# A change to a kernel

A Trainium2 kernel in raw Bass. Each change is traced through the code before it is run; then its result is given, and at the end why.

## The inputs

From the reference program:

~~~python
kernel_name = 'mk_gnn_preln_d4_gnn_r8_8a9d0d'
~~~

The reference program's inputs, by name, type and shape:

~~~text
x: float32 [6250, 128]
src: int32 [106250]
dst: int32 [106250]
edge_attr_128: float32 [106250, 128]
L0_gnn_g_token: float32 [1, 128]
L0_gnn_Wg_in_w: float32 [128, 128]
L0_gnn_Wg_in_b: float32 [128]
L0_gnn_ln1_g: float32 [128]
L0_gnn_ln1_b: float32 [128]
L0_gnn_eps: float32 []
L0_gnn_msg_w: float32 [128, 128]
L0_gnn_msg_b: float32 [128]
L0_gnn_lin_w: float32 [128, 128]
L0_gnn_lin_b: float32 [128]
L0_gnn_ln2_g: float32 [128]
L0_gnn_ln2_b: float32 [128]
L0_gnn_Wq: float32 [128, 64]
L0_gnn_Wk: float32 [128, 64]
L0_gnn_Wphi: float32 [64]
L0_gnn_Wy_w: float32 [128, 128]
L0_gnn_Wy_b: float32 [128]
L0_gnn_We_w: float32 [64, 128]
L0_gnn_We_b: float32 [128]
L0_gnn_ln3_g: float32 [128]
L0_gnn_ln3_b: float32 [128]
L0_gnn_ffn_w1: float32 [128, 256]
L0_gnn_ffn_b1: float32 [256]
L0_gnn_ffn_w2: float32 [256, 128]
L0_gnn_ffn_b2: float32 [128]
L1_gnn_u: float32 [64, 128]
L1_gnn_W0: float32 [128, 384]
L1_gnn_b0: float32 [128]
L1_gnn_W1: float32 [128, 128]
L1_gnn_b1: float32 [128]
L1_gnn_W2: float32 [128, 128]
L1_gnn_b2: float32 [128]
L1_gnn_g0: float32 [128]
L1_gnn_bt0: float32 [128]
L1_gnn_g1: float32 [128]
L1_gnn_bt1: float32 [128]
L1_gnn_g2: float32 [128]
L1_gnn_bt2: float32 [128]
L2_gnn_W_self: float32 [128, 128]
L2_gnn_W_inter: float32 [128, 128]
L3_gnn_W_msg: float32 [128, 128]
L3_gnn_b_msg: float32 [128]
L3_gnn_w_ih: float32 [384, 128]
L3_gnn_w_hh: float32 [384, 128]
L3_gnn_b_ih: float32 [384]
L3_gnn_b_hh: float32 [384]
L3_gnn_ln_gamma: float32 [128]
L3_gnn_ln_beta: float32 [128]
~~~

## The kernel

This version passes the check below. Parts that the changes do not touch are left out, as marked.

~~~python
import math
from contextlib import ExitStack
import concourse.bass as bass
from concourse import mybir
F32 = mybir.dt.float32
I32 = mybir.dt.int32
BF16 = mybir.dt.bfloat16
ALU = mybir.AluOpType
ACT = mybir.ActivationFunctionType
AX = mybir.AxisListType
P = 128
D = 128
N = 6250
E = 106250
NB = -(-N // P)
# ... lines 16 to 20 left out
EJ = E // P
ER = E - EJ * P
EC = EJ + 1
BT = 10
RING = 2 * BT
CHUNKS = -(-(E // P + NB) // RING) * RING
TURNS = CHUNKS // RING
BATCHES = CHUNKS // BT
BSTRIDE = 12
# ... lines 30 to 33 left out
PAY = D + 3
ROW = D + PAY
# ... lines 36 to 61 left out
for _n, _w in (("ident", P), ("strict", P), ("ones", P), ("iota", 2 * P), ("before", NB), ("upto", NB),
               ("blocks", NB), ("starts", NB), ("part", 1), ("gbase", P // 4)):
# ... lines 64 to 83 left out
def gnn_kernel(nc, x, src, dst, edge_attr, chunk_numbers, const, weights, rows, out):
    ctx = ExitStack()
    with ctx:
# ... lines 87 to 105 left out
        arena = sb("arena", [P, RING * ROW + 2 * (BT * P + 64) + BT * P + GB * KY + 2 * BT * ATTN + NB * ATTN])
        A_OH = RING * ROW
# ... lines 108 to 111 left out
        ring = arena[:, 0:A_OH].rearrange("p (k w) -> p k w", w=ROW)
# ... lines 113 to 118 left out
        onehot = oh_f[:, 0:RING * P].rearrange("p (k s) -> p k s", k=RING)
        identb = sb("identb", [P, P], BF16)
        meta_s = sb("meta_s", [P, CHUNKS + 2 * BT, 2])
# ... lines 122 to 126 left out
        ends = meta_s[:, 0:EC, :]
        blk_s = sb("blk_s", [1, BATCHES * BSTRIDE], I32)
# ... lines 129 to 155 left out
        ps = ctx.enter_context(nc.psum_tensor("ps", [P, 8 * 512], F32))
        def c_(n, lo=0, hi=None):
            a, w = CONST[n]
            return cst[:, a + lo:a + (w if hi is None else hi)]
# ... lines 160 to 165 left out
        def over(v, n):
            return v.unsqueeze(1).to_broadcast([P, n, v.shape[1]])
        def along(v, w):
            return v.unsqueeze(2).to_broadcast([P, v.shape[1], w])
# ... lines 170 to 227 left out
        HW_ = 3 * D + 2
        hspw = arena[:, A_OH:A_OH + NB * HW_ // 2].bitcast(BF16).rearrange("p (b w) -> p b w", w=HW_)
        hsp = hspw[:, :, 0:3 * D].rearrange("p b (s d) -> p b s d", d=D)
# ... lines 231 to 237 left out
        arows = [ring[:, 0:BT, :], ring[:, BT:RING, :], behind]
# ... lines 239 to 250 left out
        MCOL = 7 * 512
        iota_ps = ps[:, MCOL:MCOL + 2 * P]
# ... lines 253 to 274 left out
        s_pay = [sem(f"s_pay{i}") for i in range(2)]
        s_oh = [sem(f"s_oh{i}") for i in range(2)]
# ... lines 277 to 287 left out
        class Chain:
# ... lines 289 to 295 left out
            def loop(self, turn, per):
                self.turn, self.per, self.first = turn, per, self.n
            def end(self, turns):
                assert self.n - self.first == self.per, (self.n - self.first, self.per)
                self.turn = None
                self.n = self.first + self.per * turns
# ... lines 302 to 304 left out
        SCAT_TURNS = EJ // RING
        SCAT_LEFT = EJ - SCAT_TURNS * RING
# ... lines 307 to 311 left out
        def columns_done(slot):
            return SCAT_TURNS + (slot <= SCAT_LEFT)
        def row_base(slot, n):
            if slot >= RING:
                uses = -(-(PADS - (slot - RING)) // BT) + (0 if n < 2 else len(range(2, BATCHES, ADEEP)))
# ... lines 317 to 320 left out
        def free(eng, n, bt, deep=2):
            eng.wait_ge(S["s_ps"], bt * BT + (PS0[n] + RING - (deep - 1) * BT))
        def product(n, bt, k):
            return bt * BT + (PS0[n] + RING + k + 1)
        IDX0 = [2 * SCAT_TURNS + 2]
# ... lines 326 to 332 left out
        def _(sp):
# ... lines 334 to 344 left out
            for h in range(2):
                sp.dma_start(ring[:, h * BT:(h + 1) * BT, D:2 * D], ea[:, h * BT:(h + 1) * BT, :])\
                    .then_inc(s_pay[h], 16)
# ... lines 348 to 350 left out
            with sp.Fori(1, SCAT_TURNS) as turn:
                for h in range(2):
                    for k in range(BT):
                        sp.wait_ge(s_row[h * BT + k], turn * 16)
                    sp.dma_start(ring[:, h * BT:(h + 1) * BT, D:2 * D],
                                 ea[:, bass.ds(turn * RING + h * BT, BT), :]).then_inc(s_pay[h], 16)
            for k in range(BT):
                sp.wait_ge(s_row[k], SCAT_TURNS * 16)
            sp.dma_start(ring[:, 0:BT, D:2 * D], ea[:, SCAT_TURNS * RING:EJ, :]).then_inc(s_pay[0], 16)
            sp.wait_ge(s_row[BT], SCAT_TURNS * 16)
            sp.dma_start(ring[0:ER, BT, D:2 * D], edge_attr[EJ * P:E, :]).then_inc(s_pay[1], 16)
# ... lines 362 to 368 left out
            with sp.Fori(0, TURNS) as turn:
                for h in range(2):
                    free(sp, 0, turn * 2 + h)
                    sp.dma_start(ring[:, h * BT:(h + 1) * BT, D:ROW],
                                 pl[:, bass.ds(turn * RING + h * BT, BT), :]).then_inc(s_pay[h], 16)
# ... lines 374 to 408 left out
        def _(pool):
            def batch(n, bt, lot, table, width, count=BT, deep=2):
# ... lines 411 to 413 left out
                for k in range(lot, lot + count):
                    if k == lot + BT // 2:
                        free(pool, n, bt, deep)
                        hold(pool)
                    to = ring[:, k, 0:width] if k < RING else arows[2][:, k - RING, 0:width]
# ... lines 419 to 421 left out
            def general(n, table, nodes_, at_least):
                w = pool.alloc_register(f"pool_wide{n}")
                pool.load([w], wide[0:1, 0:1])
                with pool.If_ne(w, 0):
                    pool.wait_ge(*at_least)
                    with pool.Fori(0, EC) as c:
# ... lines 428 to 432 left out
                        pool.indirect_dma_start(
                            out=ring[:, 0, 0:D], out_offset=None, in_=table,
# ... lines 435 to 446 left out
            def meta(turn, h, count=BT):
                at_ = turn * RING + h * BT
                pool.tensor_copy(ring[:, h * BT:h * BT + count, 2 * D + 1:ROW], ends[:, bass.ds(at_, count), :])
                pool.tensor_copy(sidx[:, h * BT:h * BT + count], pos[:, bass.ds(at_, count)]).then_inc(S["s_idx"], 1)
            def scatter(turn, h, after=BT, first=False):
                pool.wait_ge(s_pay[h], turn * 16 + 16)
                pool.wait_ge(S["s_idx"], turn * 2 + h + 1)
                hold(pool)
                for k in range(BT):
# ... lines 456 to 461 left out
                    pool.indirect_dma_start(
                        out=payload,
                        out_offset=bass.IndirectOffsetOnAxis(ap=sidx[:, h * BT + k:h * BT + k + 1], axis=0),
                        in_=ring[:, h * BT + k, D:ROW], in_offset=None).then_inc(s_row[h * BT + k], 16)
# ... lines 466 to 485 left out
            turns(SEGS[2][0] // RING - 1, SCAT_TURNS)
            scatter(SCAT_TURNS, 0, 1)
            pool.wait_ge(s_pay[1], SCAT_TURNS * 16 + 16)
            pool.wait_ge(S["s_idx"], 2 * SCAT_TURNS + 2)
            pool.indirect_dma_start(
                out=payload, out_offset=bass.IndirectOffsetOnAxis(ap=sidx[0:ER, BT:BT + 1], axis=0),
                in_=ring[0:ER, BT, D:ROW], in_offset=None).then_inc(s_row[BT], 16)
# ... lines 493 to 499 left out
            with pool.Fori(0, BATCHES // ADEEP) as turn:
                for h in range(ADEEP):
                    batch(1, turn * ADEEP + h, h * BT, ky_table, KY, deep=ADEEP)
            assert BATCHES % ADEEP == 1
            batch(1, BATCHES - 1, 0, ky_table, KY, deep=ADEEP)
# ... lines 505 to 511 left out
        def _(dve):
            chain = Chain(dve, dve_step)
            v = nc.vector
            def bucket():
                dve.wait_ge(s_keys, 32)
                chain(v.tensor_scalar(hi_i, key_i, 7, None, ALU.arith_shift_right))
                chain(v.tensor_scalar(lo_i, key_i, P - 1, None, ALU.bitwise_and))
                v.tensor_copy(ends[:, :, 0], lo_i)
                v.tensor_copy(ends[:, :, 1], oth_i)
                chain(v.tensor_copy(hi, hi_i))
                chain(v.memset(pos, 0.0))
                a = CONST["blocks"][0]
                spare = (*spares, *spares, masks[0].bitcast(F32))
                dve.sem_inc(S["k_cnt"], 2)
                with dve.Fori(0, NB // 7) as b7:
                    for j in range(7):
                        dve.wait_ge(S["k_cnt"], b7 * 7 + (j + 1))
                        v.tensor_scalar(spare[j], hi, cst[:, bass.ds(b7 * 7 + (a + j), 1)], 0.0, ALU.is_equal, ALU.add,
                                        accum_out=cnt[:, bass.ds(b7 * 7 + j, 1)]).then_inc(S["k_cnt"], 1)
                dve.wait_ge(S["k_cnt"], NB + 2)
                v.memset(st[:, 0:1], 0.0).then_inc(S["k_counts"], 1)
                dve.wait_ge(S["k_sums"], 1)
                chain(v.tensor_scalar(chint[0:NB, 0:1], psC[0:NB, 0:1], float(P - 1), None, ALU.add))
                chain(v.tensor_scalar(chint[0:NB, 1:2], chint[0:NB, 0:1], 7, None, ALU.arith_shift_right))
                chain(v.tensor_scalar(chcol[0:NB, 0:1], chint[0:NB, 1:2], 1.0, None, ALU.max))
                v.tensor_scalar(chb[0:NB, :], c_("ones")[0:NB, :], chcol[0:NB, 0:1], float(P), ALU.mult, ALU.mult)\
                    .then_inc(S["k_counts"], 1)
                dve.wait_ge(S["k_sums"], 2)
                chain(v.tensor_scalar(tm1[:, :], psC[:, 64:64 + NB], 1.0, None, ALU.subtract))
                chain(v.tensor_copy(endt[:, :], psC[:, 128:128 + NB]))
                chain(v.tensor_copy(chcol[0:NB, 1:2], psC[0:NB, 256:257]))
                v.tensor_scalar(ge, chunks[0:NB, :], chcol[0:NB, 1:2], None, ALU.is_ge)\
                    .then_inc(S["k_counts"], 1)
                chain(v.tensor_scalar(tt[:, :], psC[:, 192:192 + NB], c_("part"), None, ALU.add))
                chain(v.tensor_tensor(cnt[:, :], tt[:, :], endt[:, :], ALU.is_ge))
                v.scalar_tensor_tensor(padidx[:, 0:NB], cnt[:, :], FAR, tt[:, :], ALU.mult, ALU.add)\
                    .then_inc(S["pad_ready"], 1)
                dve.wait_ge(S["k_sums"], 3)
                chain(v.tensor_scalar(
                    blk_s[0:1, :].rearrange("p (b s) -> p b s", s=BSTRIDE)[:, :, 0:BT],
                    psA[0:1, 0:CHUNKS].rearrange("p (b k) -> p b k", k=BT), float(NB - 1), None, ALU.min))
                chain(v.tensor_copy(hi_ps, hi))
                def ranks(n, lo, hi_):
                    w = hi_ - lo
                    mask = [m_[:, 0:w] for m_ in masks]
                    csum = [c__[:, 0:w] for c__ in csum_ps]
                    to = pos[:, lo:hi_]
                    base = n * SEGN
                    def block_mask(b, i):
                        return v.tensor_scalar(mask[i], hi_ps[:, lo:hi_], cst[:, bass.ds(b + a, 1)], None, ALU.is_equal)
                    def block_count(b, i):
                        return v.tensor_tensor_scan(csum[i], one_ps.to_broadcast([P, w]), mask[i], tm1[:, bass.ds(b, 1)],
                                                    ALU.mult, ALU.add)
                    def carry(b, i):
                        return v.tensor_copy(tm1[:, bass.ds(b, 1)], csum[i][:, w - 1:w])
                    chain(block_mask(0, 0))
                    chain(block_count(0, 0))
                    chain(block_mask(1, 1))
                    dve.sem_inc(S["k_step"], 4)
                    with dve.Fori(0, (NB - 1) // 3) as b3:
                        for j in range(1, 4):
                            b = b3 * 3 + j
                            dve.wait_ge(S["k_step"], b3 * 12 + (base + 4 * j - 2))
                            block_count(b, j % 3).then_inc(S["k_step"], 1)
                            dve.wait_ge(S["k_step"], b3 * 12 + (base + 4 * j - 1))
                            block_mask(b + 1, (j + 1) % 3).then_inc(S["k_step"], 1)
                            v.copy_predicated(to, mask[(j - 1) % 3], csum[(j - 1) % 3]).then_inc(S["k_step"], 1)
                            carry(b - 1, (j - 1) % 3).then_inc(S["k_step"], 1)
                    assert (NB - 1) % 3 == 0
                    dve.wait_ge(S["k_step"], base + SEGN)
# ... lines 582 to 630 left out
            def degrees():
                def hot(bt, h, count=DB):
                    dve.wait_ge(S["dg_mm"], bt + 1)
                    v.tensor_tensor(hot_lo[h][:, 0:count, :], over(iota_ps[:, 0:GLO], count),
                                    along(dst_lo[:, bass.ds(bt * DB, count)], GLO), ALU.is_equal)
                    v.tensor_tensor(hot_hi[h][:, 0:count, :], over(iota_ps[:, 0:NB], count),
                                    along(dst_hi[:, bass.ds(bt * DB, count)], NB), ALU.is_equal)\
# ... lines 638 to 643 left out
                dve.wait_ge(S["dg_mm"], DBATCH + 2)
                v.tensor_copy(group_n, ps[0:GLO, 0:NB]).then_inc(S["dg_hot"], 1)
                dve.wait_ge(S["dg_mm"], DBATCH + 3)
                v.tensor_scalar(chb[0:NB, 0:GLO], c_("ones", 0, GLO)[0:NB, :], ps[0:NB, 512:513], None, ALU.mult)\
                    .then_inc(S["dg_hot"], 1)
                dve.wait_ge(S["dg_mm"], DBATCH + 4)
                v.tensor_copy(widx[0:NB, :], ps[0:NB, 576:576 + GLO]).then_inc(S["f_put"], 1)
            def windows():
                dve.wait_ge(s_win, 16 * GLO)
                for i, (lo, hi_) in enumerate(((0, FIRST), (FIRST, GLO))):
                    w = wins[i][:, :, :, 1]
                    v.tensor_tensor(w, w, c_("gbase", lo, hi_)[0:NB, :].unsqueeze(2).to_broadcast([NB, hi_ - lo, WIN]),
                                    ALU.subtract).then_inc(S["dg_hot"], 1)
                dve.wait_ge(S["w_Tc"], 4)
                chain(v.tensor_scalar(inside, fw2, 0.0, None, ALU.is_ge))
                chain(v.scalar_tensor_tensor(member, fw2, float(P), inside, ALU.is_lt, ALU.mult))
                v.reduce_sum(st[:, 24:25], member, AX.X).then_inc(S["dg_hot"], 1)
                dve.wait_ge(S["dg_mm"], DBATCH + 5)
                v.tensor_scalar(wide[:, :], ps[0:1, 640:641], float(E), None, ALU.is_lt).then_inc(S["d_wide"], 1)
            def adjacency():
                with dve.Fori(0, NB) as b:
                    for h in range(2):
                        dve.wait_ge(S["b_ps"], b * (2 * SETS) + (h + 1) * SETS)
                        at_ = b * GLO + h * HALF
                        v.tensor_tensor(bkey[h], over(iota_ps[:, 0:KEYS], HALF),
                                        along(fw1[:, bass.ds(at_, HALF)], KEYS), ALU.is_equal)
                        v.tensor_tensor(blo[h], over(iota_ps[:, 0:P], HALF),
                                        along(fw2[:, bass.ds(at_, HALF)], P), ALU.is_equal).then_inc(S["b_hot"], 1)
                dve.wait_ge(S["b_ps"], (2 * NB + 2) * SETS)
# ... lines 673 to 678 stand in the diff
            def split(h3, to, s1):
                chain(v.tensor_copy(to[:, :, 0, :], h3))
                chain(v.tensor_tensor(s1, h3, to[:, :, 0, :], ALU.subtract))
                chain(v.tensor_copy(to[:, :, 1, :], s1))
                return v.tensor_tensor(to[:, :, 2, :], s1, to[:, :, 1, :], ALU.subtract)
            def by_dst(n):
                def sums(i, turn):
                    b = turn * PB + i
                    dve.wait_ge(S["p_half"], b * 2 + (2 * PB + 2 + 2 * NB * (n - 2)))
                    a = acc_p[:, bass.ds(b, 1), 0:D].rearrange("p a d -> p (a d)")
                    if n == 2:
                        v.tensor_copy(dgi[:, bass.ds(b, 1)], ps[:, i * 512 + 3 * D:i * 512 + 3 * D + 1])
                    v.reduce_sum(a, ps[:, i * 512:i * 512 + 3 * D].rearrange("p (s d) -> p d s", d=D), AX.X)\
                        .then_inc(S["d_free"], 1)
                with dve.Fori(0, PTURNS) as turn:
                    for i in range(PB):
                        sums(i, turn)
                sums(0, PTURNS)
                dve.wait_ge(S["d_free"], PB + NB * (n - 1))
                w = dve.alloc_register(f"dve_wide{n}")
                dve.load([w], wide[0:1, 0:1])
                with dve.If_ne(w, 0):
                    if n == 2:
                        v.memset(dgi[:, :], 0.0)
                    v.memset(ring[:, 0, D:D + 1], 1.0)
                    v.memset(big[:, 0:(NB + 1) * SW], 0.0).then_inc(S["f_step"], 1)
                    dve.wait_ge(S["f_step"], FSTEP * (n - 1) + 1)
                    with dve.Fori(0, EC) as c:
                        with dve.Fori(0, NB) as b:
                            i = c * NB + b
                            v.tensor_tensor(st[:, 0:1], key_d[:, bass.ds(c, 1)], c_("starts")[:, bass.ds(b, 1)],
                                            ALU.subtract).then_inc(S["f_step"], 1)
                            dve.wait_ge(S["f_step"], i * 2 + (2 + FSTEP * (n - 1)))
                            v.tensor_scalar(onehot[:, 0, :], c_("iota", 0, P), st[:, 0:1], None, ALU.is_equal)\
# ... lines 713 to 721 left out
            def by_src():
                dve.wait_ge(S["t_ev"], TBANKS)
                w = dve.alloc_register("dve_wide1")
                dve.load([w], wide[0:1, 0:1])
                with dve.If_ne(w, 0):
# ... lines 727 to 730 left out
                    with dve.Fori(0, EC) as c:
                        with dve.Fori(0, NB) as b:
                            i = c * NB + b
                            v.tensor_tensor(st[:, 0:1], src_key[:, bass.ds(c, 1)], c_("starts")[:, bass.ds(b, 1)],
                                            ALU.subtract).then_inc(S["f_step"], 1)
                            dve.wait_ge(S["f_step"], i * 2 + 2)
                            v.tensor_scalar(onehot[:, 0, :], c_("iota", 0, P), st[:, 0:1], None, ALU.is_equal)\
# ... lines 738 to 749 left out
            v.memset(meta_s[:, CHUNKS:CHUNKS + 2 * BT, :], 0.0)
            chain(v.memset(one_ps, 1.0))
            v.memset(padrow[:, D + 1:D + 2], LOW).then_inc(S["pad_ready"], 1)
            chain(v.memset(ring[:, :, 2 * D:2 * D + 1], 1.0))
            dve.wait_ge(s_const, 32)
            v.tensor_copy(identb[:, :], c_("ident"))
            chain(v.tensor_copy(iota_ps, c_("iota")))
# ... lines 757 to 759 left out
            dve.wait_ge(s_x, 16)
            with dve.Fori(0, NG) as t:
                chain.loop(t, 5)
                hg = hst[:, bass.ds(t * GB, GB), :]
                norm(t, hg, g3(early[0]))
                chain(v.tensor_scalar(hg, g3(early[0]), 0.0, None, ALU.max))
            chain.end(NG)
            v.reduce_sum(early[2][:, 0:D], hst[:, :, :].rearrange("p b d -> p d b"), AX.X).then_inc(S["g_in"], 1)
            dve.wait_ge(S["g_out"], 1)
            chain(v.scalar_tensor_tensor(col[:, 0:1], psC[:, 0:1], 1.0 / N, w_("g_token"), ALU.mult, ALU.add))
            v.tensor_scalar(chb[:, :], c_("ones"), col[:, 0:1], None, ALU.mult).then_inc(S["g_in"], 1)
            dve.wait_ge(S["g_out"], 2)
            chain(v.tensor_tensor(early[2][:, 0:D], psC[:, 64:64 + D], r_("Wg_b"), ALU.add))
            chain(v.tensor_tensor(hst[:, :, :], hst[:, :, :], over(early[2][:, 0:D], NB), ALU.add))
            with dve.Fori(0, NG) as t:
                chain.loop(t, 5)
                xg = xn1[:, bass.ds(t * GB, GB), :]
                norm(t + NG, hst[:, bass.ds(t * GB, GB), :], g3(early[0]))
                chain(v.tensor_tensor(g3(early[1]), g3(early[0]), over(r_("ln1_g"), GB), ALU.mult))
                v.tensor_tensor(xg, g3(early[1]), over(r_("ln1_b"), GB), ALU.add).then_inc(S["xn1_ready"], 1)
            chain.end(NG)
            windows()
            adjacency()
            for t in range(NG):
                split(xn1[:, t * GB:(t + 1) * GB, :], hsp[:, t * GB:(t + 1) * GB, :, :], g3(aggT[:, 0:GW]))\
                    .then_inc(S["hsp"], 1)
                dve.wait_ge(S["hsp"], t + 1)
            by_src()
            dve.wait_ge(S["t_mm"], 2 * NB)
# ... lines 789 to 800 stand in the diff
                    dve.wait_ge(S["s_ps"], product(0, bt, k))
# ... lines 802 to 821 stand in the diff
                chain.loop(t, 14)
                T = temps
                for q in range(2):
                    chain(v.tensor_tensor(c3(T[3], q), over(r_("msg_b"), size(q)), along(deg[:, at(t, q)], D), ALU.mult))
                    dve.wait_ge(S["n1_msg"], t * 2 + (q + 1))
                    chain(v.scalar_tensor_tensor(c3(T[2], q), xn1[:, at(t, q), :], col[:, 1:2],
                                                 c3(psC, q), ALU.mult, ALU.add))
                    v.tensor_tensor(cols(T[2], q), cols(T[2], q), cols(T[3], q), ALU.add).then_inc(S["n1_t"], 1)
                for q in range(2):
                    dve.wait_ge(S["n1_lin"], t * 2 + (q + 3))
                    chain(v.tensor_tensor(c3(T[3], q), c3(psC, q), over(r_("lin_b"), size(q)), ALU.add))
                    hg = hst[:, at(t, q), :]
                    chain(v.scalar_tensor_tensor(hg, c3(T[3], q), 0.0, hg, ALU.max, ALU.add))
                    norm(t * 2 + (2 * NG + q), hg, c3(T[4], q), HALVES[q][0], size(q), "n1_z")
                for q in range(2):
                    lo, hi_ = HALVES[q]
                    dve.wait_ge(S["n1_q"], t * 2 + (q + 3))
                    dve.wait_ge(S["ky_stored"], t * 16 + 16)
                    pq = psB[:, lo * HID:hi_ * HID].rearrange("p (b d) -> p b d", d=HID)
                    v.tensor_copy(kyt[:, lo:hi_, 0:ATTN], pq[:, :, ATTN:2 * ATTN])
                    v.tensor_tensor(kyt[:, lo:hi_, ATTN:KY], pq[:, :, 2 * ATTN:HID], over(r_("Wy_b"), size(q)), ALU.add)\
                        .then_inc(S["n1_ky"], 1)
            chain.end(NG)
            dve.wait_ge(S["n1_q"], 2 * NG + 2)
            chain(v.memset(behind[:, :, D + 2 * ATTN:D + 2 * ATTN + 1], 1.0))
            chain(v.memset(ring[:, :, D + 2 * ATTN:D + 2 * ATTN + 1], 1.0))
            chain(v.memset(mrun[:, :], LOW))
            v.memset(mb[:, :], LOW).then_inc(S["zeroed"], 1)
            dve.sem_inc(S["a_free"], 2 * APAIRS)
            def a_hot(bt, h):
                free(dve, 1, bt, ADEEP)
                for k in range(BT):
                    ins = v.tensor_scalar(abit[h][:, k, :], c_("iota", 0, P), meta_s[:, bass.ds(bt * BT + k, 1), 0], None,
                                          ALU.is_equal)
                ins.then_inc(S["a_hot"], 1)
            def a_args(bt, h, use):
                for k in range(h * BT, (h + 1) * BT):
                    dve.wait_ge(s_row[k], use * 16 + (16 + row_base(k, 1)))
# ... lines 860 to 862 left out
            def a_scores(bt, h):
                dve.wait_ge(S["a_e"], bt + 1)
                chain(v.tensor_tensor(pr, arows[h][:, :, KY:KY + ATTN], over(r_("phi"), BT), ALU.mult))
                chain(v.reduce_sum(sc[:, :], pr, AX.X))
                chain(v.scalar_tensor_tensor(sc[:, :], meta_s[:, bass.ds(bt * BT, BT), 0], 0.0, sc[:, :],
# ... lines 868 to 873 left out
            def a_sums(bt, h, bs, pairs):
                for k in range(2 * pairs.start, 2 * pairs.stop):
                    dve.wait_ge(S["s_ps"], product(1, bt, k | 1))
                    dve.wait_ge(S["a_free"], bt * BT + (2 * APAIRS + k))
                    a = acc_a[:, bass.ds(bs[k], 1), :].rearrange("p a d -> p (a d)")
                    p = ps[:, pair_at(h, k):pair_at(h, k) + AGW]
                    if k == 0:
                        v.tensor_copy(mblk[:, bass.ds(bs[0], BT)], mb[:, h:h + 1].to_broadcast([P, BT]))
# ... lines 882 to 891 left out
            with dve.Fori(0, BATCHES // ADEEP) as turn:
                chain.loop(turn, ADEEP * 4)
                for h in range(ADEEP):
                    bt, h1, h2 = turn * ADEEP + h, (h + 1) % ADEEP, (h + 2) % ADEEP
                    bs = blocks(blk_s, bt)
# ... lines 897 to 899 left out
                    a_sums(bt, h, bs, range(0, 1))
                    a_max(bt + 1)
                    a_sums(bt, h, bs, range(1, BT // 2))
            chain.end(BATCHES // ADEEP)
            bs = blocks(blk_s, BATCHES - 1)
            a_sums(BATCHES - 1, 0, bs, range(0, BT // 2))
# ... lines 906 to 914 left out
            with dve.Fori(0, NG) as t:
                chain.loop(t, 4 + 2 * (5 + 3) + 2 * (4 + 4))
# ... lines 917 to 922 left out
                for q in range(2):
                    lo, hi_ = HALVES[q]
                    g, hg = at(t, q), hst[:, at(t, q), :]
                    chain(v.tensor_tensor(c3(T[3], q), over(r_("We_b"), size(q)), along(acc_a[:, g, AGW - 1], D), ALU.mult))
# ... lines 927 to 929 left out
                    chain(v.tensor_tensor(c3(T[2], q), c3(T[2], q), along(st[:, 48 + lo:48 + hi_], D), ALU.mult))
                    chain(v.tensor_tensor(hg, hg, c3(T[2], q), ALU.add))
                    norm(t * 4 + (4 * NG + q), hg, c3(T[4], q), lo, size(q), "n2_z")
                for q in range(2):
                    lo, hi_ = HALVES[q]
                    g, hg = at(t, q), hst[:, at(t, q), :]
                    v.tensor_tensor(c3(T[7], q), att3[:, g, 0:D], along(tt[:, g], D), ALU.mult)
                    dve.wait_ge(S["n2_ffn"], t * 2 + (q + 1))
                    chain(v.tensor_tensor(c3(T[2], q), c3(psA, q), over(r_("ffn_b2"), size(q)), ALU.add))
# ... lines 939 to 945 left out
            chain.end(NG)
# ... lines 947 to 970 left out
            with dve.Fori(0, NG) as t:
                chain.loop(t, 10)
# ... lines 973 to 980 left out
                v.tensor_tensor(g3(T[4]), hg, along(outn[:, gs], D), ALU.mult).then_inc(S["n3_hs"], 1)
                dve.wait_ge(S["n3_hs"], t + 2)
                chain(split(g3(T[4]), hsp[:, gs, :, :], g3(T[3])))
            chain.end(NG)
            v.memset(hspw[:, :, 3 * D:3 * D + 1], 1.0).then_inc(S["hsp"], 1)
# ... lines 986 to 992 left out
            with dve.Fori(0, NG) as t:
                chain.loop(t, 2 * (3 + 4))
# ... lines 995 to 998 left out
                for q in range(2):
# ... lines 1000 to 1003 left out
                    chain(v.tensor_tensor(c3(T[7], q), c3(psB, q), along(inn[:, g], D), ALU.mult))
# ... lines 1005 to 1008 left out
            chain.end(NG)
# ... lines 1010 to 1021 left out
            chain(v.tensor_tensor(xs, xs, over(r_("beta"), NB), ALU.add))
# ... lines 1023 to 1044 left out
            def finish(t, q):
                dve.wait_ge(S["n5_hnT"], t * 2 + q + 3)
                norm(t * 2 + (11 * NG + q), c3(psA, q), c3(T[6], q), HALVES[q][0], size(q))
                chain(v.tensor_tensor(c3(T[6], q), c3(T[6], q), over(r_("gamma"), size(q)), ALU.mult))
# ... lines 1049 to 1064 left out
        def _(act):
            chain = Chain(act, act_step)
            a = nc.scalar
            def copy(out_, in_):
                return a.activation(out_, in_, ACT.Copy)
# ... lines 1070 to 1092 left out
            for r in range(4):
                act.wait_ge(S["w_T"], r + 1)
                for i, f in enumerate((fw1, fw2)):
                    bank = (2 + r % 2 * 2 + i) * 512
                    ins = copy(f.rearrange("p (h g) -> p g h", g=GLO)[:, r * RG:(r + 1) * RG, :],
                               ps[:, bank:bank + RG * NB].rearrange("p (g h) -> p g h", h=NB))
                ins.then_inc(S["w_Tc"], 1)
            def evict(turn, i):
                b = turn * 2 + i
                to = stage[i].rearrange("p (h g d) -> p g h d", h=NB, d=GD)
                for n in range(2 * SETS):
# ... lines 1104 to 1107 left out
                    copy(to[:, n * SETG:(n + 1) * SETG, :, :],
                         ps[:, bank:bank + 1024].rearrange("p (g c) -> p g c", g=SETG)[:, :, 0:KEYS]
                         .rearrange("p g (h d) -> p g h d", d=GD)).then_inc(S["b_ev"], 1)
                act.wait_ge(S["b_ev"], b * (2 * SETS) + (2 * SETS + 2))
                a.dma_start(atab[bass.ds(b, 1), :, :].rearrange("b p c -> p (b c)"), stage[i])\
                    .then_inc(s_stage[i], 16)
            with act.Fori(0, NB // 2) as turn:
                for i in range(2):
                    evict(turn, i)
            evict(NB // 2, 0)
            def turned_load(i):
                r, b = divmod(i, NB)
                lo = sum(HP[:r]) * P
                if i >= PB:
                    act.wait_ge(S["t_mm"], i - PB + 1)
                a.dma_start_transpose(turned[i % PB][:, 0:HP[r] * P].rearrange("p (h s) -> p h s", s=P),
                                      atab[b:b + 1, :, lo:lo + HP[r] * P].rearrange("b p c -> (b p) c"))\
                    .then_inc(s_piece[i % PB], 16)
            def turned_out(r):
                act.wait_ge(S["t_mm"], (r + 1) * NB)
                first = sum(HP[:r]) * P
                for lo in range(0, HP[r] * P, 512):
                    hi_ = min(lo + 512, HP[r] * P)
                    copy(aggT[:, first + lo:first + hi_], ps[:, lo:hi_]).then_inc(S["t_ev"], 1)
            for i in range(2):
                act.wait_ge(s_stage[i], 16 + 16 * (NB // 2 + (i < NB % 2)))
            for i in range(NB + PB - 1):
                turned_load(i)
            turned_out(0)
            for i in range(NB + PB - 1, 2 * NB):
# ... lines 1138 to 1143 stand in the diff
                for q in range(2):
                    copy(cols(T[1], q), aggT[:, bass.ds(t * GW + HALVES[q][0] * P, size(q) * P)])\
                        .then_inc(S["n1_Tc"], 1)
                for q in range(2):
                    act.wait_ge(S["n1_T"], t * 4 + (q + 1))
                    copy(cols(T[0], q), cols(psA, q)).then_inc(S["n1_Tc"], 1)
                stds(t * 2 + 2 * NG)
                for q in range(2):
                    act.wait_ge(S["n1_T"], t * 4 + (q + 3))
                    a.activation(cols(T[1], q), cols(psA, q), ACT.Identity, bias=w_("ln2_b"), scale=w_("ln2_g"))\
                        .then_inc(S["n1_Tc"], 1)
                for q in range(2):
                    lo, hi_ = HALVES[q]
                    act.wait_ge(S["n1_qky"], t * 2 + (q + 1))
                    pq = psB[:, lo * HID:hi_ * HID].rearrange("p (b d) -> p b d", d=HID)
                    copy(qst[:, at(t, q), :], pq[:, :, 0:ATTN]).then_inc(S["n1_q"], 1)
            act.wait_ge(S["zeroed"], 1)
            def a_turned(bt):
                act.wait_ge(S["a_T"], bt + 1)
                act.wait_ge(S["a_q"], bt)
                copy(onehotT[:, :], psT).then_inc(S["a_Tc"], 1)
            def a_tanh(bt, h):
                act.wait_ge(S["a_z"], bt + 1)
                a.activation(arows[h][:, :, KY:KY + ATTN], zt, ACT.Tanh).then_inc(S["a_e"], 1)
            def a_weights(bt, h):
                act.wait_ge(S["a_mb"], bt + 1)
                chain(copy(mb[:, h:h + 1], ps[:, MCOL + P:MCOL + P + 1]))
                chain(a.activation(mb[:, 3 + h:4 + h], mb[:, h:h + 1], ACT.Copy, scale=-1.0))
                before = (h - 1) % ADEEP
                a.activation(mb[:, 6 + h:7 + h], mb[:, before:before + 1], ACT.Exp, bias=mb[:, 3 + h:4 + h])
                chain(a.activation(wexp[:, :], sc[:, :], ACT.Exp, bias=mb[:, 3 + h:4 + h]))
            def a_weighted(bt, h):
                for k in range(BT):
                    if 2 * k >= BT:
                        act.wait_ge(S["a_w"], bt * BT + (2 * k - 9))
                    a.activation(ahot[h][:, k, :], abit[h][:, k, :], ACT.Copy, scale=wexp[:, k:k + 1])\
                        .then_inc(S["a_w"], 1)
            def a_index(bt, h):
                copy(idx[:, h * BT:(h + 1) * BT], meta_s[:, bass.ds(bt * BT, BT), 1]).then_inc(S["s_idx"], 1)
# ... lines 1183 to 1189 left out
            with act.Fori(0, BATCHES // ADEEP) as turn:
                chain.loop(turn, ADEEP * 3)
# ... lines 1192 to 1198 left out
            chain.end(BATCHES // ADEEP)
# ... lines 1200 to 1204 left out
            with act.Fori(0, NG) as t:
                T = temps
                act.wait_ge(S["n2_o0"], t * 2 + 2)
                for q in range(2):
                    lo, hi_ = HALVES[q]
                    ue = T[0][:, lo * ATTN:hi_ * ATTN].rearrange("p (b d) -> p b d", d=ATTN)
                    copy(ue, acc_a[:, at(t, q), D:D + ATTN]).then_inc(S["n2_ue"], 1)
                for q in range(2):
                    act.wait_ge(S["n2_T"], t * 6 + (q + 1))
                    copy(cols(T[1][0:ATTN, :], q), cols(psA[0:ATTN, :], q)).then_inc(S["n2_Tc"], 1)
                stds(t * 4 + 4 * NG)
                for q in range(2):
                    act.wait_ge(S["n2_T"], t * 6 + (q + 3))
                    a.activation(cols(T[1], q), cols(psA, q), ACT.Identity, bias=w_("ln3_b"), scale=w_("ln3_g"))\
                        .then_inc(S["n2_Tc"], 1)
                for q in range(2):
                    act.wait_ge(S["n2_hid"], t * 2 + (q + 1))
                    for k in range(2):
                        ins = a.activation(cols(T[5 + k], q), cols(psB[:, 1024 * k:], q), ACT.Relu,
                                           bias=w_("ffn_b1", k, k + 1))
                    ins.then_inc(S["n2_relu"], 1)
                stds(t * 4 + (4 * NG + 2))
                for q in range(2):
                    act.wait_ge(S["n2_T"], t * 6 + (q + 5))
                    copy(cols(T[0], q), cols(psA, q))
                    copy(cols(T[1], q), cols(psC, q)).then_inc(S["n2_Tc"], 1)
                for q in range(2):
                    act.wait_ge(S["n2_o0"], t * 2 + (q + 3))
                    a.activation(h_f[:, bass.ds(t * GW + HALVES[q][0] * P, size(q) * P)], cols(psB, q), ACT.Relu,
                                 bias=col[:, 2:3]).then_inc(S["n2_r0"], 1)
            rooted(2)
            for i in (1, 2):
                with act.Fori(0, NG) as t:
                    act.wait_ge(S["l1_mm"], t + 1 + NG * (i - 1))
                    a.activation(big[:, bass.ds(t * GW + (i - 1) * NP, GW)], psB[:, 0:GW], ACT.Relu,
                                 bias=col[:, 10 + i:11 + i]).then_inc(S["l1_relu"], 1)
                rooted(2 + i)
            act.wait_ge(S["bn_ac"], 3)
            with act.Fori(0, NG) as t:
                act.wait_ge(S["n3_T"], t + 1)
                a.activation(temps[0], big[:, bass.ds(t * GW + NP, GW)], ACT.Identity, bias=col[:, 9:10],
                             scale=col[:, 8:9]).then_inc(S["n3_o"], 1)
# ... lines 1247 to 1249 left out
            with act.Fori(0, NG) as t:
                T = temps
                for q in range(2):
                    act.wait_ge(S["n4_mm"], t * 2 + (q + 1))
                    copy(c3(T[0], q), acc_p[:, at(t, q), 0:D])
                    copy(c3(T[3], q), hst[:, at(t, q), :]).then_inc(S["n4_in"], 1)
                for i, (to, bank) in enumerate(((1, psA), (6, psC), (5, psA))):
                    for q in range(2):
                        act.wait_ge(S["n4_T"], t * 6 + (2 * i + q + 1))
                        copy(cols(T[to], q), cols(bank, q)).then_inc(S["n4_Tc"], 1)
# ... lines 1260 to 1262 left out
            def turned_sums(t):
                for q in range(2):
# ... lines 1265 to 1267 left out
                    copy(cols(sums_t, q), cols(psB[:, 1024:], q)).then_inc(S["n5_sTc"], 1)
            turned_sums(0)
            for t in range(NG):
                for q in range(2):
# ... lines 1272 to 1274 left out
                    a.activation(cols(T[0], q), cols(psB[:, 1024:], q), ACT.Identity, bias=col[:, 3:4])
                    copy(cols(T[1], q), cols(psC, q)).then_inc(S["n5_Tc"], 1)
                if t:
                    stds((t - 1) * 2 + 11 * NG)
                for q in range(2):
                    act.wait_ge(S["n5_rz"], t * 2 + q + 1)
                    for k in range(2):
                        ins = a.activation(cols(T[4 + k], q), cols(psB[:, 1024 * k:], q), ACT.Tanh, scale=0.5,
                                           bias=col[:, 24 + k:25 + k])
                    ins.then_inc(S["n5_rza"], 1)
                for q in range(2):
                    act.wait_ge(S["n5_npre"], t * 2 + q + 1)
                    a.activation(cols(T[0], q), cols(T[6], q), ACT.Tanh, bias=w_("b_ih", 2, 3)).then_inc(S["n5_n"], 1)
# ... lines 1288 to 1291 left out
        def _(pe):
            m = nc.tensor
            ident = c_("ident")
# ... lines 1295 to 1311 left out
            def bucket():
                pe.wait_ge(S["k_counts"], 1)
                m.matmul(psC[0:NB, 0:1], cnt[:, :], c_("ones", 0, 1), start=True, stop=True)\
# ... lines 1315 to 1317 left out
                before, upto = c_("before")[0:NB, :], c_("upto")[0:NB, :]
                m.matmul(psC[:, 64:64 + NB], ch, before, start=True, stop=False)
                m.matmul(psC[:, 64:64 + NB], c_("strict"), cnt[:, :], start=False, stop=True)
                m.matmul(psC[:, 128:128 + NB], ch, upto, start=True, stop=True)
                m.matmul(psC[:, 192:192 + NB], ch, before, start=True, stop=False)
                m.matmul(psC[:, 192:192 + NB], c_("ones"), cnt[:, :], start=False, stop=True)
                m.matmul(psC[0:NB, 256:257], upto, chcol[0:NB, 0:1], start=True, stop=True).then_inc(S["k_sums"], 1)
                pe.wait_ge(S["k_counts"], 3)
                for lo in range(0, CHUNKS, 512):
                    hi_ = min(lo + 512, CHUNKS)
                    ins = m.matmul(psA[0:1, lo:hi_], c_("ones", 0, 1)[0:NB, :], ge[:, lo:hi_], start=True, stop=True)
                ins.then_inc(S["k_sums"], 1)
            regs = [pe.alloc_register(f"pe_blk{k}") for k in range(BT)]
            def degrees():
# ... lines 1332 to 1346 left out
                m.matmul(ps[0:NB, 512:513], group_n, c_("ones", 0, 1)[0:GLO, :], start=True, stop=True).then_inc(S["dg_mm"], 1)
                pe.wait_ge(S["dg_hot"], DBATCH + 2)
                starts = ps[0:NB, 576:576 + GLO]
                m.matmul(starts, group_n, c_("strict", 0, GLO)[0:GLO, :], start=True, stop=False)
                m.matmul(starts, c_("before")[0:NB, :], chb[0:NB, 0:GLO], start=False, stop=True)\
                    .then_inc(S["dg_mm"], 1)
            def windows():
# ... lines 1354 to 1364 left out
                m.matmul(ps[0:1, 640:641], st[:, 24:25], c_("ones", 0, 1), start=True, stop=True)\
# ... lines 1366 to 1378 left out
            def by_dst(n):
                def product(i, turn):
# ... lines 1381 to 1383 left out
                    for q in range(2):
                        for h in range(HP[q]):
                            k = h + q * HP[0]
                            w = 3 * D + (n == 2)
                            ins = m.matmul(ps[:, i * 512:i * 512 + w], pieces[i][q][:, h, :], hspw[:, k, 0:w],
# ... lines 1389 to 1395 left out
                w = pe.alloc_register(f"pe_wide{n}")
                pe.load([w], wide[0:1, 0:1])
                with pe.If_ne(w, 0):
                    with pe.Fori(0, EC) as c:
                        pe.wait_ge(S["f_row"], c * 16 + (16 + 16 * EC * (n - 1)))
                        hold(pe)
                        with pe.Fori(0, NB) as b:
                            pe.wait_ge(S["f_hot"], c * NB + b + (1 + NB * EC * (n - 1)))
                            m.matmul(ps[:, 0:D + 1], onehot[:, 0, :], ring[:, 0, 0:D + 1], start=True, stop=True)\
                                .then_inc(S["f_ps"], 1)
            def by_src():
                pe.wait_ge(S["b_ev"], NB * 2 * SETS + 2)
                for r in range(2):
                    for b in range(NB):
                        i = r * NB + b
                        if r == 0 and b % GB == 0:
                            pe.wait_ge(S["hsp"], b // GB + 1)
                        pe.wait_ge(s_piece[i % PB], 16 * (i // PB + 1))
                        for s_ in range(3):
                            for lo in range(0, HP[r] * P, 512):
                                hi_ = min(lo + 512, HP[r] * P)
                                if r == 1 and b == 0 and s_ == 0:
                                    pe.wait_ge(S["t_ev"], lo // 512 + 1)
                                ins = m.matmul(ps[:, lo:hi_], hsp[:, b, s_, :], turned[i % PB][:, lo:hi_],
                                               start=b == 0 and s_ == 0, stop=b == NB - 1 and s_ == 2)
                        ins.then_inc(S["t_mm"], 1)
                pe.wait_ge(S["d_wide"], 1)
                w = pe.alloc_register("pe_wide1")
                pe.load([w], wide[0:1, 0:1])
                with pe.If_ne(w, 0):
                    pe.wait_ge(S["t_ev"], TBANKS)
                    with pe.Fori(0, EC) as c:
                        pe.wait_ge(S["f_row"], c * 16 + 16)
                        hold(pe)
                        with pe.Fori(0, NB) as b:
# ... lines 1431 to 1437 stand in the diff
            opened(pe, ("b_ps",), 2 * SETS)
            opened(pe, ("p_half",), 2 * PB)
            pe.sem_inc(S["s_ps"], RING)
            pe.wait_ge(s_const, 32)
            bucket()
            degrees()
            pe.wait_ge(S["g_in"], 1)
            m.matmul(psC[:, 0:1], early[2][:, 0:D], c_("ones", 0, 1), start=True, stop=True).then_inc(S["g_out"], 1)
            pe.wait_ge(S["g_in"], 2)
            m.matmul(psC[:, 64:64 + D], chb[:, :], w_("Wg"), start=True, stop=True).then_inc(S["g_out"], 1)
            windows()
            adjacency()
            by_src()
            with pe.Fori(0, TURNS) as turn:
                for h in range(2):
                    pe.wait_ge(s_oh[h], turn + 1)
                    pe.wait_ge(s_pay[h], turn * 16 + 16 + 16 * (SCAT_TURNS + 1))
                    for k in range(BT):
                        slot = h * BT + k
                        pe.wait_ge(S["s_free"], turn * RING + (slot + 1))
# ... lines 1458 to 1464 stand in the diff
                    pe.wait_ge(S["n1_Tc"], t * 6 + (q + 1))
                    nodes(psC, [(T[1], w_("msg"))], q).then_inc(S["n1_msg"], 1)
                for q in range(2):
                    pe.wait_ge(S["n1_t"], t * 2 + (q + 1))
                    turnT(T[2], psA, q).then_inc(S["n1_T"], 1)
                for q in range(2):
                    pe.wait_ge(S["n1_Tc"], t * 6 + (q + 3))
                    nodes(psC, [(T[0], w_("lin"))], q).then_inc(S["n1_lin"], 1)
                for q in range(2):
                    pe.wait_ge(S["n1_z"], t * 2 + (q + 1))
                    turnT(T[4], psA, q).then_inc(S["n1_T"], 1)
                for q in range(2):
                    pe.wait_ge(S["n1_Tc"], t * 6 + (q + 5))
                    pe.wait_ge(S["n1_q"], t * 2 + (q + 1))
                    pe.wait_ge(S["n1_ky"], t * 2 + (q + 1))
                    nodes(psB, [(T[1], w_("qky"))], q, HID, HID).then_inc(S["n1_qky"], 1)
            pe.wait_ge(S["n1_q"], 2 * NG + 2)
            pe.wait_ge(S["n1_ky"], 2 * NG + 2)
            def a_turn(bt, h):
                pe.wait_ge(S["a_hot"], bt + 1)
                pe.wait_ge(S["a_Tc"], bt)
                for k in range(BT):
                    ins = m.transpose(psT[:, k * P:(k + 1) * P], abit[h][:, k, :], identb[:, :])
                ins.then_inc(S["a_T"], 1)
            def a_q(bt):
                pe.load(regs, blk_s[0:1, bass.ds(bt * BSTRIDE, BT)])
                bs = [pe.snap(r, min_val=0, max_val=NB - 1) for r in regs]
                pe.wait_ge(S["a_Tc"], bt + 1)
                pe.wait_ge(S["a_z"], bt)
                for k in range(BT):
                    q = qst[:, bass.ds(bs[k], 1), :].rearrange("p a d -> p (a d)")
# ... lines 1496 to 1501 left out
            def a_maxb(bt):
                pe.wait_ge(S["a_mr"], bt + 1)
                m.matmul(ps[:, MCOL + P:MCOL + P + 1], c_("ones")[0:1, :], mrun[0:1, 0:1], start=True, stop=True)\
# ... lines 1505 to 1517 left out
            with pe.Fori(0, BATCHES // ADEEP) as turn:
# ... lines 1519 to 1528 left out
            a_products(BATCHES - 1, 0, range(0, 5))
# ... lines 1530 to 1596 left out
            m.matmul(psC[:, 0:1], chb[:, :], c_("ones", 0, 1), start=True, stop=False)
            m.matmul(psC[:, 0:1], hst[0:LAST, NB - 1, :], c_("ones", 0, 1)[0:LAST, :], start=False, stop=True)\
# ... lines 1599 to 1644 left out
def _constants(np):
# ... lines 1646 to 1650 left out
    put("strict", np.triu(np.ones((P, P)), 1))
    put("ones", np.ones((P, P)))
    put("iota", np.tile(np.arange(2 * P), (P, 1)))
    put("before", np.triu(np.ones((NB, NB)), 1))
    put("upto", np.triu(np.ones((NB, NB))))
    put("blocks", np.tile(np.arange(NB), (P, 1)))
# ... lines 1657 to 1725 left out
~~~

## The check

Each version is built for the chip and then run in the instruction-level simulator with its race detector on. The run must end, and the outputs must be finite and agree with the reference within bounds. A version can fail by a data race, a semaphore race, a deadlock, NaN or inf, wrong values, a read of memory that it has not written, or a refusal by the build. The simulator fills memory that was never written with NaN and refuses most reads of bytes that still belong to an earlier tile.

## Change 1, to the kernel above

~~~diff
--- before.py
+++ after.py
@@ -673,6 +673,7 @@
                 for i in range(2):
                     dve.wait_ge(s_stage[i], 16 + 16 * (NB // 2 + (i < NB % 2)))
             regs = [dve.alloc_register(f"dve_blk{k}") for k in range(BT)]
+            pair = regs + [dve.alloc_register(f"dve_pair{k}") for k in range(BSTRIDE)]
             def blocks(table, bt, count=BT):
                 dve.load(regs[:count], table[0:1, bass.ds(bt * BSTRIDE, count)])
                 return [dve.snap(r, min_val=0, max_val=NB - 1) for r in regs[:count]]
@@ -789,12 +790,6 @@
             chain(v.memset(att[:, :], 0.0))
             chain(v.tensor_scalar(col[:, 1:2], r_("eps"), 1.0, None, ALU.add))
             dve.sem_inc(S["s_free"], BANKS)
-            def p_hot(bt, h, use):
-                dve.wait_ge(s_pay[h], use * 16 + 16 + 16 * (SCAT_TURNS + 1))
-                lot = slice(h * BT, (h + 1) * BT)
-                chain(v.tensor_copy(meta_s[:, bass.ds(bt * BT, BT), :], ring[:, lot, 2 * D + 1:ROW]))
-                v.tensor_tensor(onehot[:, lot, :], over(iota_ps[:, 0:P], BT),
-                                along(meta_s[:, bass.ds(bt * BT, BT), 0], P), ALU.is_equal).then_inc(s_oh[h], 1)
             def p_sums(bt, h, bs, chunks_):
                 for k in chunks_:
                     bank = (1 + (h * BT + k) % BANKS) * 512
@@ -802,20 +797,11 @@
                     dve.wait_ge(S["s_free"], bt * BT + (BANKS + k))
                     a = att3[:, bass.ds(bs[k], 1), :].rearrange("p a d -> p (a d)")
                     v.tensor_tensor(a, a, ps[:, bank:bank + SW], ALU.add).then_inc(S["s_free"], 1)
-            p_hot(0, 0, 0)
-            with dve.Fori(0, TURNS - 1) as turn:
-                chain.loop(turn, 2)
+            with dve.Fori(0, TURNS) as turn:
+                dve.load(pair, blk_s[0:1, bass.ds(turn * 2 * BSTRIDE, BSTRIDE + BT)])
                 for h in range(2):
-                    bt = turn * 2 + h
-                    bs = blocks(blk_s, bt)
-                    p_sums(bt, h, bs, range(0, BT // 2))
-                    p_hot(bt + 1, 1 - h, turn + h)
-                    p_sums(bt, h, bs, range(BT // 2, BT))
-            chain.end(TURNS - 1)
-            p_hot(BATCHES - 1, 1, TURNS - 1)
-            for h in range(2):
-                bt = BATCHES - 2 + h
-                p_sums(bt, h, blocks(blk_s, bt), range(0, BT))
+                    bs = [dve.snap(r, min_val=0, max_val=NB - 1) for r in pair[h * BSTRIDE:h * BSTRIDE + BT]]
+                    p_sums(turn * 2 + h, h, bs, range(0, BT))
             dve.wait_ge(S["s_free"], BANKS + CHUNKS)
             chain(v.tensor_copy(deg[:, :], att3[:, :, D]))
             with dve.Fori(0, NG) as t:
@@ -1138,6 +1124,20 @@
                 turned_load(i)
             turned_out(1)
             act.wait_ge(S["added"], 1)
+            with act.Fori(0, TURNS) as turn:
+                chain.loop(turn, 2)
+                for h in range(2):
+                    bt, lot = turn * 2 + h, slice(h * BT, (h + 1) * BT)
+                    free(act, 0, bt)
+                    act.wait_ge(s_pay[h], turn * 16 + 16 + 16 * (SCAT_TURNS + 1))
+                    copy(meta_s[:, bass.ds(bt * BT, BT), :], ring[:, lot, 2 * D + 1:ROW])
+                    for k in range(h * BT, (h + 1) * BT):
+                        ins = a.activation(onehot[:, k, :], iota_ps[:, 0:P], ACT.Abs, scale=-1.0,
+                                           bias=ring[:, k, 2 * D + 1:2 * D + 2])
+                    chain(ins)
+                    a.activation(onehot[:, lot, :], onehot[:, lot, :], ACT.Relu, scale=-1.0,
+                                 bias=c_("ones", 0, 1)).then_inc(s_oh[h], 1)
+            chain.end(TURNS)
             act.wait_ge(S["s_free"], BANKS + CHUNKS)
             with act.Fori(0, NG) as t:
                 T = temps
@@ -1431,7 +1431,6 @@
                             pe.wait_ge(S["f_hot"], c * NB + b + 1)
                             m.matmul(ps[:, 0:P], ring[:, 0, 0:D], onehot[:, 0, :], start=True, stop=True)\
                                 .then_inc(S["f_ps"], 1)
-            filler = hspw[:, NB - 2, 0:2 * D]
             opened(pe, PE_OPEN)
             opened(pe, ("n3_T",), 1)
             opened(pe, ("dg_mm",))
@@ -1458,7 +1457,6 @@
                         bank = (1 + slot % BANKS) * 512
                         m.matmul(ps[:, bank:bank + SW], onehot[:, slot, :], ring[:, slot, D:D + SW],
                                  start=True, stop=True).then_inc(S["s_ps"], 1)
-                        m.matmul(ps[:, 0:2 * D], identb[:, :], filler, start=True, stop=True)
             with pe.Fori(0, NG) as t:
                 T = temps
                 for q in range(2):
~~~

### Trace

1. The hunks, in order.
 - DVE registers: `pair` is `regs` plus 12 new registers, 22 in all.
 - DVE one-hot: `p_hot` is removed. It touched `meta_s`, `onehot`, `iota_ps`, `s_oh` and the `s_pay` wait.
 - DVE sums: one `Fori(0, TURNS)` with a 22-word load of `blk_s`, two sets of ten snaps, and `p_sums` over `att3`, the product banks and `s_free`.
 - ACT: a new loop after `added`. It reads `ring`, `iota_ps` (bank 7) and `ones`, writes `meta_s` and `onehot`, and increments `s_oh`.
 - PE: the name `filler` goes, and so does the extra matmul into `ps[:, 0:2 * D]`.

2. Sizes. N = 6250 gives NB = 49. EJ = 830, and CHUNKS is 879 rounded up to a multiple of 20, so 880. TURNS = 44 and BATCHES = 88, ROW = 259. `blk_s` has 88 * 12 = 1056 words.

3. Load indices. Turn 0 reads words 0..21, turn 1 reads 24..45, turn 43 reads 1032..1053, all inside 1056. The destination list has 22 registers and the source 22 words. `pair[0:10]` is batch 2*turn, and `pair[12:22]` begins at word 24*turn + 12, which is batch 2*turn + 1. All twenty block numbers land as before.

4. Are all 22 words written? The printed writer fills `[:, :, 0:BT]`, so words 10 and 11 of each row of twelve are outside it. The load puts them in `pair[10]` and `pair[11]`. The slices `pair[0:10]` and `pair[12:22]` leave both out: neither is snapped nor used as an address. Any clear of `blk_s` would be in omitted lines. The words are int32 and pass through no arithmetic, so a NaN fill has no path to an output. A refusal is possible only if register loads are checked for written bytes. This remains an open risk.

5. Are 22 registers too many? The old body also made two sets of ten snaps, and the attention loop makes one set per `h` from `regs`. The lasting growth is 12 registers. The register limit is not printed and the Trainium skill does not say it, so no failure follows.

6. `p_sums` order. It waits `product(0, bt, k)` and then `s_free` >= bt*10 + BANKS + k. At bt = 0, k = 0 the initial `sem_inc` of BANKS meets the second wait. At bt = 87, k = 9 the value needed is BANKS + 879, which the 879 earlier sums supply. Each sum therefore waits for the one before it, so two chunks of the same block in `att3` are ordered. The end value BANKS + 880 equals BANKS + CHUNKS.

7. ACT slot reuse. `free(act, 0, bt)` asks `s_ps` >= bt*10 + PS0 + 10. The last product of bt-2 has value (bt-2)*10 + PS0 + 30, the same number. For bt = 0 and 1 the opening increment of RING = 20 is enough. At bt = 87 it is the last product of batch 85. PE has thus finished reading a half of `onehot` before ACT rewrites it.

8. Payload wait. SP increments `s_pay[h]` by 16 after a load gated by the same `free`. During the scatter phase each half receives SCAT_TURNS + 1 loads (one before, SCAT_TURNS - 1 in the loop, one last piece). That is SCAT_TURNS + 1 in all, matching the offset in `turn * 16 + 16 + 16 * (SCAT_TURNS + 1)`. ACT reads only landed data.

9. Can SP overwrite `ring` while ACT still reads the key column? The next load of that half needs the products of the batch. PE needs `s_oh[h]` >= turn + 1, which the last Relu posts. Copy and Abs come earlier on ACT, whose queue the Trainium skill's PSUM page calls strict FIFO, and `chain(ins)` stands before the Relu. The overwrite comes after.

10. ACT in-place read-after-write. Ten Abs instructions write `onehot`, and the Relu reads all ten slots. Is only the last one awaited? The chain is on the last of ten in-order instructions, so the earlier nine are done too. Two chains a turn match `chain.loop(turn, 2)`, and `chain.end(TURNS)` advances by 88.

11. Values. Abs gives |key - s|, and Relu(1 - that) gives 1 at equality and 0 at every other integer. Keys are `lo_i`, 0..127. A pad row carries `LOW` in column D+1, which lands in ring column 2D+1. A large finite magnitude gives 0. `LOW` is not printed, but it also fills `mb`, which feeds Exp differences, so an infinity there would spoil those.

12. Legality. The bias is an fp32 `[P, 1]` column of `ring`, the input `iota_ps` is PSUM, the output is SBUF; all are ScalarE operands. The Trainium skill's ScalarE page places abs and relu in every table set.

13. Bank collision. ACT reads bank 7 (`MCOL = 7 * 512`). In this phase DVE reads and PE writes banks 1 + slot % BANKS. BANKS is not printed, but `iota_ps` was already live through the old loop, so those products cannot cover bank 7 without destroying it. DVE no longer reads bank 7 here. Two engines do not meet on it.

14. First write of `onehot`. `hspw` begins at `A_OH` and may share bytes with `onehot`, and PE reads `hsp` until `t_mm` = 2*NB. ACT passed `turned_out(1)`, which waits `(1 + 1) * NB` = 98, and then `added`. So the reads of `hsp` are over.

15. Deadlock over `added`? DVE sums now need PE, which needs ACT, which needs `added`. Its increment is in omitted lines. No printed line of the DVE product loop or after it supplies it; the gap inside `by_src` lies before this loop. PE and DVE reach the loop without any one-hot, and no printed cycle appears.

16. Removed waits. DVE no longer waits `s_pay`, yet later reads `meta_s` and writes `ring`. Each `product` wait carries SP's load, ACT's copy and `s_oh` through PE, so all 88 batches are ordered before `a_hot`.

17. PE. The filler matmul wrote bank 0 and posted nothing, and the real product keeps its increment. No printed line uses `filler` afterwards.

18. Weighing. Ordering, counts and one-hot arithmetic close. The riskiest new access is the reuse of `onehot` by ACT, closed by `free(act, 0, bt)`. What stays open is the load of two padding words per turn, which would be a read of unwritten memory if the simulator checks register loads, and, less so, the register count. Neither feeds a value, so a pass is the likelier outcome.

Verdict before the run: it passes the check (chance of passing: 62 in 100).

### Result

The version read memory that it had not written, or went out of bounds.

~~~text
RuntimeError: Attempt to read data for sbuf tensor blk_s (id: 20) accessed memory that's partially uninitialized
~~~

## Trying a fix

Step 4 holds the fault. The message's `blk_s` (id 20) is "partially uninitialized" because words 10 and 11 of each row have no visible writer, and the load of 22 words spans them. Two loads of BT words avoid them and still fill both register sets before any sum.

~~~diff
--- before.py
+++ after.py
@@ -799,5 +799,6 @@
                     v.tensor_tensor(a, a, ps[:, bank:bank + SW], ALU.add).then_inc(S["s_free"], 1)
             with dve.Fori(0, TURNS) as turn:
-                dve.load(pair, blk_s[0:1, bass.ds(turn * 2 * BSTRIDE, BSTRIDE + BT)])
+                for h in range(2):
+                    dve.load(pair[h * BSTRIDE:h * BSTRIDE + BT], blk_s[0:1, bass.ds((turn * 2 + h) * BSTRIDE, BT)])
                 for h in range(2):
                     bs = [dve.snap(r, min_val=0, max_val=NB - 1) for r in pair[h * BSTRIDE:h * BSTRIDE + BT]]
~~~

Each load now reads words 0..9 of one row of twelve, exactly what the minimum writes, and fills the ten registers that are snapped. The last starts at word 87 * 12 = 1044 and ends at 1053, inside 1056. No register or semaphore count changes. The main risk is a fault the early stop hid, in ACT's one-hot values, the left-out lines around `added`, or memory shared with `onehot`. The printed ordering closes, so a pass is likelier. Chance of passing: 77 in 100.

The patched version passed the check.

The pass confirms that the 22-word load was the fault, and that the ACT one-hot loop, the joined DVE loop and the PE loop without its filler hold under this check; the patched version was not run on a chip. The patch cures the fault and adds no wait. It gives up the single load per turn, and leaves `pair[10]` and `pair[11]` allocated with no use in the printed lines.

## Why change 1 failed

The rule comes from the check, which forbids a read of unwritten memory; the run shows that it covers register loads, whatever becomes of the registers. The removed calls were protected by their shape: `blocks(blk_s, bt)` reads `bass.ds(bt * BSTRIDE, count)` with count 10 and stops before the gap.

On a chip, likely no harm: `pair[10]` and `pair[11]` take arbitrary bits, but the slices `pair[0:10]` and `pair[12:22]` never snap them (not run).

The trace in hindsight. Step 4 went wrong in its close. It had the right words, writer and registers, then left "A refusal is possible only if register loads are checked for written bytes" as an open risk. Use of the value does not matter to a check on reads, and the stated check names "a read of memory that it has not written" without exempting loads. Step 18 repeated the error by weighing that "Neither feeds a value". Only a writer in omitted lines could have closed the gap.

Step 4's remark that a NaN fill has no path to an output answers a different failure.

Step 9's "The overwrite comes after" holds through `s_oh` and the product count. Step 11's argument that `LOW` is finite, drawn from its use in `mb`, is an inference, not a printed value. The patched version keeps both sets of lines and passes.

To carry over. When two strided loads are merged into one contiguous load, check that the padding between the rows has a writer; under this check the read itself fails, even if the loaded registers are never used.
